# A change to a kernel

A Trainium2 kernel in Tile. Each change is traced through the code before it is run; then its result is given, and at the end why.

## The inputs

The reference program's inputs, by name, type and shape:

~~~text
x: float32 [2708, 512]
adj: float32 [2708, 2708]
L1_gnn_Wks: float32 [8, 512, 64]
L1_gnn_Wqs: float32 [8, 512, 64]
L1_gnn_Wvs: float32 [8, 512, 64]
L1_gnn_Wo: float32 [8, 64, 512]
L2_gnn_W1: float32 [512, 512]
L2_gnn_b1: float32 [512]
L2_gnn_W3: float32 [512, 512]
L2_gnn_b3: float32 [512]
L2_gnn_Wf: float32 [512, 512]
L2_gnn_bf: float32 [512]
L3_gnn_W: float32 [512, 512]
L3_gnn_b: float32 [512]
~~~

## The kernel

This version passes the check below. Parts that the changes do not touch are left out, as marked.

~~~python
from contextlib import ExitStack
from functools import partial
import concourse.bass as bass
import concourse.tile as tile
from concourse import mybir
from concourse.masks import make_identity
from concourse._compat import with_exitstack
FP = mybir.dt.float32
FR = mybir.dt.float32r
BF = mybir.dt.bfloat16
HF = mybir.dt.float16
U32 = mybir.dt.uint32
# ... lines 13 to 19 left out
P = 128
# ... lines 21 to 27 left out
DENSE = 6
LEAD = 3
CHUNKS = (0, 10, 9, 8, 7, 7, 7, 7, 6, 6, 6, 6, 6, 6, 6, 5, 6, 5, 5, 5, 5, 2)
# ... lines 31 to 50 left out
):
    nc = tc.nc
    N, D = x.shape
    H, _, DK = wk_d.shape
    NT = (N + P - 1) // P
# ... lines 56 to 64 left out
    NCL = max(CHUNKS[LEAD:])
    def rows(t):
        return min(P, N - t * P)
    def dense_of(m):
        return 0 if m == NT - 1 else DENSE
# ... lines 70 to 80 left out
    hidr = dram.tile([N + 1 - DENSE * P, D], FP, name="hidr")
# ... lines 82 to 89 left out
    GROUP, QUAD = 3, P // 4
    NGROUP = (NT + GROUP - 1) // GROUP
    BEHIND = DENSE * P
    WIDE, LOW = (N - BEHIND) // 4, BEHIND // 2
    assert WIDE * 4 == N - BEHIND and WIDE < BLK and LOW * 2 == BEHIND
    cnt_b = dram.tile([NGROUP + 1, P, WIDE], BF, name="cnt_b")
    cnt_l = dram.tile([NGROUP + 1, P, LOW], BF, name="cnt_l")
    rank_b = dram.tile([NGROUP, GROUP, 4 * WIDE + 1], HF, name="rank_b")
# ... lines 98 to 123 left out
    def norm(pool, xt, n, dst, func=AF.Identity):
# ... lines 125 to 135 left out
        return shifted.ins, nc.scalar.activation(
            dst[:n], xt[:n], func, scale=rstd[:n], bias=shift[:n]
        ).ins
# ... lines 139 to 154 left out
        nc.scalar.activation(lo, lo.bitcast(FP), AF.Copy, scale=-SHIFT)
# ... lines 156 to 172 left out
    ) as ps_y:
# ... lines 174 to 177 left out
        nc.gpsimd.dma_start(out=hidr[N - DENSE * P :], in_=zero)
# ... lines 179 to 185 left out
        for t, v in ((cnts, 0.0), (sums_sgn, 0.0), (ends, 0.0), (tiny, NORM_EPS * NORM_EPS)):
            nc.gpsimd.memset(t, v)
        for t in range(NT):
            nc.gpsimd.memset(caps[:, t : t + 1], float(CHUNKS[t] * P + 1))
        if TAIL:
            nc.gpsimd.memset(tops[:, NFULL, :], 0.0)
            nc.gpsimd.memset(tops[:, NFULL, 0:1], 2.0)
            nc.gpsimd.memset(at_top[:, NFULL, :], 0)
        def flags():
            score = wp.tile([P, NT, 2], FP, name="score", bufs=1)
            nc.vector.tensor_scalar(
                score, tops[:, :, 0:2], 1.0, MASK_SCALE, op0=ALU.subtract, op1=ALU.mult
            )
            nc.vector.tensor_tensor(bad[:, :NT], score[:, :, 1], score[:, :, 0], ALU.is_ge)
            nc.vector.tensor_tensor(
                bad[:, BAD_NEG : BAD_NEG + NT], sums_sgn, cnts, ALU.not_equal
            )
            nc.vector.tensor_tensor(bad[:, BAD_MANY : BAD_MANY + NT], ends, caps, ALU.is_gt)
        counts = hp.tile([P, GROUP, QUAD], BF, name="counts")
        nc.gpsimd.memset(counts, 0.0)
        for i in range(GROUP):
            nc.gpsimd.memset(counts[:, i, i : i + 1], 1.0)
        ahead_of = hp.tile([P, P], FP, name="ahead_of")
        nc.vector.memset(ahead_of, 0.0)
        for d in range(QUAD, P, QUAD):
            nc.vector.tensor_add(ahead_of[:, d:], ahead_of[:, d:], ident[:, : P - d])
        place_i = hp.tile([P, NCH], I32, name="place_i")
        nc.gpsimd.iota(place_i, pattern=[[P, NCH]], base=1, channel_multiplier=1)
        places = hp.tile([P, NCH], FP, name="places")
        nc.vector.tensor_copy(places, place_i)
        pending, pending_c = [], []
        def in_slab():
            return slabs.tile([P, N], FP, name="ar", bufs=3).bitcast(HF)
        def count(masks):
            ms = list(masks)
            r, g = len(ms), NGROUP if ms[0] == 0 else ms[0] // GROUP
            for num, w, first, dst in ((2, LOW, 0, cnt_l), (4, WIDE, BEHIND, cnt_b)):
                bank = ps_list.tile([P, BLK], FP, name="list")
                for b in range(num):
                    c0 = first + b * w
                    for i, m in enumerate(ms):
                        n = rows(m)
                        nc.tensor.matmul(
                            bank[b * QUAD : (b + 1) * QUAD, :w],
                            counts[:n, m % GROUP, :],
                            masks[m][:n, c0 : c0 + w],
                            start=(i == 0),
                            stop=(i == r - 1),
                        )
                k = num * QUAD
                t = hp.tile([P, w], BF, name=f"counts{num}")
                nc.scalar.copy(t[:k], bank[:k, :w])
                pending_c.append(
                    lambda t=t, k=k, dst=dst: nc.sync.dma_start(out=dst[g, :k], in_=t[:k])
                )
            return t
        def degrees():
            total = in_slab()[: (NGROUP + 1) * GROUP, :N].bitcast(BF)
            for g in range(NGROUP + 1):
                load_counts(g, GROUP, total[g * GROUP : (g + 1) * GROUP])
            deg = ps_list.tile([P, NT], FP, name="list")
            for t in range(NT):
                n = rows(t)
                nc.tensor.matmul(
                    deg[:n, t : t + 1],
                    total[:, t * P : t * P + n],
                    ones_b[: (NGROUP + 1) * GROUP],
                    start=True,
                    stop=True,
                )
            nc.vector.reciprocal(rdeg[:, :NFULL], deg[:, :NFULL])
            if TAIL:
                nc.vector.reciprocal(rdeg[:TAIL, NFULL:], deg[:TAIL, NFULL:])
        def load_counts(g, r, dst):
            for num, w, first, src in ((2, LOW, 0, cnt_l), (4, WIDE, BEHIND, cnt_b)):
                nc.sync.dma_start(
                    out=dst[:, first : first + num * w].rearrange("i (b w) -> i b w", b=num),
                    in_=src[g, : num * QUAD].rearrange("(b i) w -> i b w", b=num)[:r],
                )
        def rank_blocks(ms, last_block):
# ... lines 266 to 275 stand in the diff
            nc.vector.tensor_tensor_scan(rk, rk, rk, offs[:, 0:1], ALU.add, ALU.max)
            nc.vector.tensor_scalar_add(end, row_end[:, wide - 1 : wide], 1.0)
            for b in range(4):
                w = wide + b // 3
                nc.sync.dma_start(
                    out=rank_b[ms[0] // GROUP, : len(ms), b * wide : b * wide + w],
                    in_=row_end[b * QUAD : b * QUAD + len(ms), :w],
                )
        def rank_rows(ms):
            both = in_slab()
            m = ms[-1]
            r = m % GROUP + 1
            first = dense_of(m) * P
            total = both[QUAD : QUAD + r, :N].bitcast(BF)
            rank = both[:r, :N]
            load_counts(m // GROUP, r, total)
            nc.vector.tensor_scalar_min(rank[:, first:], total[:, first:], 1.0)
            nc.vector.tensor_tensor_scan(
                rank[:, first:], rank[:, first:], rank[:, first:], 0.0, ALU.add, ALU.max
            )
            nc.vector.tensor_scalar_add(both[:r, N : N + 1], rank[:, N - 1 : N], 1.0)
            nc.sync.dma_start(
                out=rank_b[m // GROUP, :r, : N - first + 1] if first else rank_l,
                in_=both[:r, first : N + 1],
            )
        ranks_of = {}
        def load_ranks(m):
            first = dense_of(m) * P
            num = N - first
            if first:
                ranks = slabs.tile([P, N + 1 - BEHIND], HF, name="ranks", bufs=2)
                q = m % GROUP
                row = rank_b[m // GROUP, q : q + 1, : num + 1]
            else:
                ranks, row = in_slab(), rank_l
            ranks = ranks[:, : num + 1]
            nc.sync.dma_start(out=ranks, in_=row.to_broadcast([P, num + 1]))
            ranks_of[m] = ranks
        def search(m):
            first = dense_of(m) * P
            num = N - first
            ranks = ranks_of.pop(m)
            end = ends[:, m : m + 1]
            nc.vector.tensor_copy(end, ranks[:, num : num + 1])
            want = wp.tile([P, NCH], FP, name="want")
            nc.vector.tensor_scalar(want, places, end, None, op0=ALU.min)
            for c0 in range(0, CHUNKS[m], 8):
                c = slice(c0, c0 + 8)
                at = wp.tile([P, 8], U32, name="found")
                nc.vector.max_index(at, want[:, c], ranks)
                nc.vector.tensor_scalar(
                    idx_g[:, m, c],
                    at,
                    float(N - first),
                    float(first),
                    op0=ALU.min,
                    op1=ALU.add,
                )
                nc.vector.tensor_scalar(
                    idx_a[:, m, c],
                    at,
                    float(N - 1 - first),
                    float(N // UNIT),
                    op0=ALU.min,
                    op1=ALU.mult,
                )
        NGG = NT - DENSE
        h0 = {}
        def load_h0(ts):
            for t in ts:
                h0[t] = hp.tile([P, D], FP, name=f"h{t}")
                nc.sync.dma_start(out=h0[t][: rows(t)], in_=x[span(t)])
        def norm_h0(ts):
            for t in ts:
                n = rows(t)
                norm(wp, h0[t], n, h0[t], AF.Relu)
                nc.gpsimd.dma_start(out=h0d[span(t)], in_=h0[t][:n])
        wv = wset.tile([P, H, NCD, DK], FP, name="wa0")
        wo = wset.tile([P, NCD, D], FP, name="wa1")
        def load_values():
# ... lines 356 to 378 left out
        def load_scores(last):
            for i, src in enumerate((wq_d, wk_d)):
# ... lines 381 to 386 left out
                scores.append(wqk)
# ... lines 388 to 400 left out
        FIRST = list(range(LEAD, LEAD + GROUP))
        ZERO = list(range(LEAD))
        LATE = FIRST + ZERO[1:]
        masks, row, slab = {}, {}, {}
# ... lines 405 to 414 left out
        def row_norm(m):
# ... lines 416 to 429 left out
            masks[m], row[m] = sgn, (rn, deg, cnt)
# ... lines 431 to 448 left out
        def gather_adj(m):
            n, num = rows(m), CHUNKS[m]
            for c0 in range(0, num, NCL):
                k = min(NCL, num - c0)
# ... lines 453 to 457 left out
                        in_=adj_units,
                        element_offset=dense_of(m) * P * N + m * P,
                        in_offset=bass.IndirectOffsetOnAxis(
                            ap=idx_a[:, m, c0 + c : c0 + c + 1], axis=0
                        ),
                    )
                if m < LEAD:
                    nc.gpsimd.dma_start(out=listed[m][:, c0 : c0 + k], in_=ac[:, :k, :n])
            gathers[m] = ac[:, :k, :n]
        def gather_rows(m):
            gs = []
            for c in range(CHUNKS[m]):
                g = hp.tile([P, D], FP, name=f"h{DENSE + gather_slot[0] % NGG}")
                gather_slot[0] += 1
                nc.gpsimd.indirect_dma_start(
                    out=g,
                    out_offset=None,
                    in_=h0d[:, :],
                    in_offset=bass.IndirectOffsetOnAxis(ap=idx_g[:, m, c : c + 1], axis=0),
                )
                gs.append(g)
            gathers[m] = gathers[m], gs
        PIECE0 = 6
        tiles_d = list(range(DENSE))
        tiles_r = list(range(DENSE, NFULL))
        in_order = [list(range(t, min(t + PIECE0, NFULL))) for t in range(0, NFULL, PIECE0)]
        dense_last = [tiles_r[i : i + PIECE0] for i in range(0, len(tiles_r), PIECE0)]
        if TAIL:
            in_order.append([NFULL])
            dense_last.append([NFULL])
        dense_last += [tiles_d[i : i + PIECE0] for i in range(0, DENSE, PIECE0)]
        blocks = {}
        def load_block(m, ts):
            n, k = rows(m), rows(ts[0])
            at = slabs.tile([P, PIECE0, P], FP, name="at", bufs=3)
            nc.sync.dma_start(
                out=at[:k, : len(ts), :n],
                in_=adj_t[
                    ts[0] * P : ts[0] * P + k * len(ts), m * P : m * P + n
                ].rearrange("(t p) m -> p t m", p=k),
            )
            return at, k
        def incidence(m):
            n = rows(m)
            rn = row[m][0]
            rb = ps_small.tile([P, P], FP, name="rb")
            nc.tensor.matmul(
                rb[:, :n], rn[:n].to_broadcast([n, P]), ident[:n, :n], start=True, stop=True
            )
            def add_head(inc, a, k, num):
                nc.vector.scalar_tensor_tensor(
                    inc,
                    a,
                    0.0,
                    rb[:k, :n].unsqueeze(1).to_broadcast([k, num, n]),
                    op0=ALU.is_gt,
                    op1=ALU.mult,
                )
                nc.vector.tensor_tensor(inc, inc, a, ALU.add)
            pairs = []
            if m >= LEAD:
                pieces = [tiles_d] if dense_of(m) else []
            else:
                pieces = in_order if m + 1 < LEAD else dense_last
            for ts in pieces:
                at, k = blocks.pop(m) if m in blocks else load_block(m, ts)
                d = (slice(0, k), slice(0, len(ts)), slice(0, n))
                inc = slabs.tile([P, PIECE0, P], FP, name="inc", bufs=3)
                add_head(inc[d], at[d], k, len(ts))
                pairs += [(inc[:k, i, :n], h0[t][:k]) for i, t in enumerate(ts)]
            if m >= LEAD:
                ac, gs = gathers.pop(m)
                pending.append(lambda: nc.sync.dma_start(out=listed[m], in_=ac))
                inc = slabs.tile([P, NCL, P], FP, name="incl")[:, : CHUNKS[m], :n]
                add_head(inc, ac, P, CHUNKS[m])
                nc.vector.tensor_tensor(
                    ac[:1, 0, :1], ac[:1, 0, :1], inc[:1, 0, :1], ALU.min
                )
                pairs += [(inc[:, c, :], g) for c, g in enumerate(gs)]
            return pairs
# ... lines 538 to 554 stand in the diff
                do_next()
                load_slab(t)
                if normed[0] + 1 < NT:
                    load_slab(order_n[normed[0] + 1])
                row_norm(t)
                row_sum(t)
                if t == 0 or t % GROUP == GROUP - 1 or t >= NT - 2:
# ... lines 562 to 568 stand in the diff
                        todo.extend(partial(search, k) for k in masks)
                        do_next(0)
                    masks.clear()
                if t in LATE:
                    slab.pop(t)
                else:
                    attended(t)
                normed[0] += 1
        def gathers_to(m):
            while near[0] <= min(m + 1, NT - 1) and near[0] in listable:
                gather_adj(near[0])
                near[0] += 1
            while far[0] <= min(m, near[0] - 1):
                gather_rows(far[0])
                far[0] += 1
        last_yo = [None]
        def after(m, hn):
            n = rows(m)
            if hn is not None:
                hTs[m] = wp.tile([P, NCD, P], FP, name="hT")
                transpose_relu(ps_tr, hn, n, hTs[m][:, :, :n])
                return
            hT = hTs.pop(m)
            yacc = ps_y.tile([P, D], FP, name="yacc")
            project(yacc, hT, n, wvo)
            yo = wp.tile([P, D], FP, name="yo")
            last_yo[0] = nc.scalar.copy(yo[:n], yacc[:n]).ins
            pending.append(
                lambda: nc.sync.dma_start(out=y[m * P : m * P + n], in_=yo[:n])
            )
        def load_x(m):
            n = rows(m)
            xs[m] = wp.tile([P, D], FP, name="xt", bufs=3)
            nc.sync.dma_start(out=xs[m][:n], in_=x[m * P : m * P + n])
        def store(m, xt):
            n = rows(m)
            pending.append(lambda: nc.sync.dma_start(out=x1[m][:n], in_=xt[:n]))
        def flush_counts():
            for issue in pending_c:
                issue()
            pending_c.clear()
        def flush():
            flush_counts()
            for issue in pending:
                issue()
            pending.clear()
        load_values()
        load_slab(0)
        load_h0(range(4))
        load_slab(FIRST[0])
        load_h0(range(4, 10))
        load_slab(FIRST[1])
        load_h0(range(10, NT))
        stats_to(0)
        norm_h0(range(4))
        incs, hns, xs, hTs = {0: incidence(0)}, {}, {}, {}
        stats_to(FIRST[0])
        wvo = value_weights()
        norm_h0(range(4, 10))
        stats_to(FIRST[1])
        norm_h0(range(10, 16))
        stats_to(FIRST[2])
        norm_h0(range(16, NT))
        gathers_to(LEAD)
        load_x(0)
        for m in range(NT):
            n = rows(m)
            if m + 1 < NT:
                load_x(m + 1)
# ... lines 638 to 657 stand in the diff
            xt = xs.pop(m)
            nc.vector.scalar_tensor_tensor(
                xt[:n], acc[:n], row.pop(m)[1][:n], xt[:n], op0=ALU.mult, op1=ALU.add
            )
            hns[m] = wp.tile([P, D], FP, name="hn")
# ... lines 663 to 669 stand in the diff
                degrees()
            for i, t in enumerate(LATE):
                if m == (NT - 8 + i if i < 2 else NT - 6 + i):
                    load_slab(t)
                if i < 2 and m == NT - 7 + i:
                    with tc.issue_after(last_v), tc.issue_after(last_s):
                        count_signs(t)
                        attended(t)
                if i == 2 and m == NT - 3:
                    with tc.issue_after(last_s):
                        count_signs(t)
            if m + 8 == NT + 1:
                todo.append(partial(rank_rows, list(range(1, LEAD))))
                todo.extend(partial(search, k) for k in range(1, LEAD))
            if m == NT // 2:
                load_scores(xt[:1, :1])
            if m == NT // 2 + 2:
                score_bound(xt[:1, :1])
            if m == NT - LEAD - 1:
                for t in range(1, LEAD):
                    gather_adj(t)
            if m == NT // 2 + 3:
                wr = load_w(wset, w1_d, "wr", lambda w: behind(w[:1, 0, :1], xt[:1, :1]))
            if m == NT // 2 + 5:
                w1 = split_w(
                    wset, wr, "wa", lambda w: behind(w[:1, :1], xt[:1, :1])
                )
                wr = load_w(wset, w3_d, "wr")
        flush()
        nc.vector.tensor_copy(idx[:, DENSE:], at_top[:, DENSE:, 0])
        after(NT - 2, None)
        after(NT - 1, hns.pop(NT - 1))
        after(NT - 1, None)
        flush()
        with tc.issue_after(last_v), tc.issue_after(last_yo[0]):
            for t in LATE[2:]:
                if t != LATE[2]:
                    count_signs(t)
                attended(t)
            nc.vector.tensor_copy(idx[:, :DENSE], at_top[:, :DENSE, 0])
            flags()
    wsetb = short.enter_context(tc.tile_pool(name="wsetb", bufs=1))
    gq = short.enter_context(tc.tile_pool(name="gq", bufs=1))
    gp = short.enter_context(tc.tile_pool(name="g", bufs=1))
    ap = short.enter_context(tc.tile_pool(name="ap", bufs=2))
    wp = short.enter_context(tc.tile_pool(name="wp", bufs=2))
    ps_a = short.enter_context(tc.tile_pool(name="ps_a", bufs=2, space=PSUM))
    ps_t = short.enter_context(tc.tile_pool(name="ps_t", bufs=2, space=PSUM))
    ps_p = short.enter_context(tc.tile_pool(name="ps_p", bufs=1, space=PSUM))
    NGG = 8
    NSLOT = NT - 2
    order_m = list(range(NFULL))
    if TAIL:
        order_m.insert(NFULL // 2, NFULL)
    order_2 = order_m[:1] + order_m[DENSE:] + order_m[1:DENSE]
    x3_last = dram.tile([P, D], FP, name="x3_last")
    idx_h = gp.tile([P, NT, NCA], U32, name="idx_h")
    NMARK = DENSE + NCA
    gather_slot = [0]
    def gathered():
        name = f"gg{gather_slot[0] % NGG}"
        gather_slot[0] += 1
        return gp.tile([P, D], FP, name=name)
    def sum_banks(dst, main, mixed, n):
        nc.scalar.activation(dst[:n], main[:n], AF.Copy, scale=1.0 - EPS12)
        nc.vector.scalar_tensor_tensor(
            dst[:n], mixed[:n], EPS12, dst[:n], op0=ALU.mult, op1=ALU.add
        )
    def sum_banks_scaled(dst, main, mixed, n):
        nc.scalar.activation(dst[:n], main[:n], AF.Copy, scale=SHIFT - 1.0)
        nc.vector.tensor_tensor(dst[:n], mixed[:n], dst[:n], ALU.add)
    def relu_parts(v, n):
        pt = ps_t.tile([P, NCD, P], FP, name="pt")
        for c in range(NCD):
            nc.tensor.transpose(pt[:, c, :n], v[:n, c * P : (c + 1) * P], ident[:n, :n])
        hi, lo, s = (
            wp.tile([P, NCD, P], FR, name=f"v_{part}") for part in ("hi", "lo", "s")
        )
        d = (slice(None), slice(None), slice(0, n))
        nc.scalar.activation(hi[d], pt[d], AF.Relu, scale=UP)
# ... lines 750 to 775 left out
    dense = [list(range(t, min(t + PIECE, DENSE))) for t in range(0, DENSE, PIECE)]
    others = [list(range(t, min(t + PIECE, NFULL))) for t in range(DENSE, NFULL, PIECE)]
    if TAIL:
        others.append([NFULL])
# ... lines 780 to 803 left out
    def aggregate(m, parts, shifted, gd, marked):
        n = rows(m)
        whole, num = dense_of(m), CHUNKS[m]
# ... lines 807 to 814 left out
        if num:
# ... lines 816 to 819 left out
        def whole_part(first_part, last_part):
            for ts in dense if dense_of(m) else []:
# ... lines 822 to 839 left out
                for i, t in enumerate(ts):
                    ghi, glo, gs_ = gs[i]
                    first, last = t == 0, t == DENSE - 1
# ... lines 843 to 848 left out
        def other_part(first_part, last_part):
            for ts in others:
                gs = [shifted(t) for t in ts]
                raw, k = load_piece(m, ts)
                for i, t in enumerate(ts):
                    nc.tensor.matmul(
# ... lines 855 to 857 left out
                        start=first_part and t == DENSE,
# ... lines 859 to 876 left out
        if marked:
            nc.sync.dma_start(out=nonzero[m], in_=nz[:, : whole + num, :n])
# ... lines 879 to 901 left out
    order_1 = list(range(DENSE, NT)) + list(range(DENSE))
# ... lines 903 to 979 left out
    def room():
# ... lines 981 to 985 left out
        for t in range(1, DENSE):
# ... lines 987 to 999 left out
        return wp.tile([P, NCD, P], FR, name=name).rearrange("p c k -> p (c k)")
    FULL = (0, 1, 2, 3)
    listed_h, marks, banks = {}, {}, {}
    def gather_h(m):
        whole, num = dense_of(m), CHUNKS[m]
        nz = marks[m] = ap.tile([P, NMARK, P], U8, name="nz", bufs=3)
        nc.sync.dma_start(out=nz[:, : whole + num, : rows(m)], in_=nonzero[m])
        gd, index = (hidr, idx_h) if whole else (hid, idx_g)
        listed_h[m] = gather(m, gd, [next(places_h) for _ in range(num)], index)
    def bank_h(m):
        if m not in banks:
            banks[m] = ps_a.tile([P, D], FP, name=("agg", "aggs")[len(opened) % 2])
            opened.append(m)
# ... lines 1013 to 1021 left out
    def whole_h(m, t0=0, t1=DENSE):
# ... lines 1023 to 1032 left out
    def listed_products(m):
        n = rows(m)
        whole, num = dense_of(m), CHUNKS[m]
        mask = ap.tile([P, NCA, P], FR, name="ac")[:, :num, :n]
        nc.scalar.copy(mask, marks[m][:, whole : whole + num, :n])
        for c, g in enumerate(listed_h.pop(m)):
            high = part_room()
            if m == order_3[0]:
                behind(high[:1, :1], halves[DENSE - 2][0][:1, :1].bitcast(FP))
# ... lines 1042 to 1055 left out
    def load_full():
        for i, t0 in enumerate(range(DENSE, NT, NCD)):
# ... lines 1058 to 1062 left out
    def full_steps():
        total = 2 * (DENSE + sum(map(len, others)))
# ... lines 1065 to 1069 left out
        for ts in dense + others:
            k = rows(ts[0])
            pairs = []
            for t in ts:
                if t < DENSE:
                    pairs.append(hidden(t))
                else:
                    hi = gq.tile([P, D], FR, name=f"gs{1 + slot % (DENSE - 1)}")
                    slot += 1
                    pairs.append(split_h(hi, full_h[t], k))
            for j, m in enumerate(FULL):
# ... lines 1081 to 1084 left out
                for i, pair in enumerate(pairs):
# ... lines 1086 to 1093 left out
    FIRST = 2
    for m in order_2:
# ... lines 1096 to 1099 left out
        if dense_of(m) and m not in FULL:
            nc.vector.tensor_scalar_add(
                idx_h[:, m, : CHUNKS[m]], idx_g[:, m, : CHUNKS[m]], float(-DENSE * P)
            )
        if m == order_2[-1]:
            for k in order_3[:FIRST]:
# ... lines 1106 to 1126 left out
        if m >= DENSE:
            r0 = (m - DENSE) * P
# ... lines 1129 to 1136 left out
    for k in order_3[:AHEAD]:
        if k not in marks:
            gather_h(k)
        whole_h(k, 0, DENSE - 1)
    for i, m in enumerate(order_3):
        listed_products(m)
        if i < AHEAD:
            whole_h(m, DENSE - 1)
# ... lines 1145 to 1165 left out
    with tc.If(general > 0):
        with tc.tile_pool(name="l0_g", bufs=2) as gp, tc.tile_pool(
            name="l0_gh", bufs=1
        ) as hp, tc.tile_pool(name="l0_gps", bufs=2, space=PSUM) as ps:
            hs = []
            for t in range(NT):
# ... lines 1172 to 1176 left out
                hs.append(h)
# ... lines 1178 to 1219 left out
        with tc.tile_pool(name="l1_qkv", bufs=1) as qkvp:
# ... lines 1221 to 1229 left out
            ) as ps_tr, tc.tile_pool(name="l1_pacc", bufs=4, space=PSUM) as ps_acc:
# ... lines 1231 to 1239 left out
                for b in range(NB):
# ... lines 1241 to 1252 left out
                    for dst, w, scale in ((kT, wk, None), (qT, wq, qk_scale)):
                        for oc in range(NCD):
# ... lines 1255 to 1263 left out
                            if scale is None:
# ... lines 1265 to 1276 left out
            ) as xp, tc.tile_pool(name="l1_st", bufs=4) as stp, tc.tile_pool(
# ... lines 1278 to 1280 left out
            ) as ps_o, tc.tile_pool(name="l1_y", bufs=1, space=PSUM) as ps_y:
                SW = 2 * BLK
                for m in range(NT):
# ... lines 1284 to 1291 left out
                    sums = stp.tile([P, H], FP, name="sums")
                    acc_o = ps_o.tile([P, D], FP, name="acc_o")
                    for h in range(H):
# ... lines 1295 to 1314 left out
                        nc.scalar.activation(
                            p[:n], p[:n], AF.Exp, bias=nmax[:n], accum_out=sums[:n, h : h + 1]
# ... lines 1317 to 1342 left out
                    nc.vector.reciprocal(rs[:n], sums[:n])
# ... lines 1344 to 1362 left out
        with ExitStack() as gen:
            atp = gen.enter_context(tc.tile_pool(name="at", bufs=2))
            wp = gen.enter_context(tc.tile_pool(name="wp", bufs=3))
# ... lines 1366 to 1385 left out
            groups = [list(range(t, min(t + GRP, NFULL))) for t in range(0, NFULL, GRP)]
            if TAIL:
                groups.append([NFULL])
# ... lines 1389 to 1406 left out
            def norm_project(xt, n, wmat, dst, bias=None):
# ... lines 1408 to 1413 left out
                if bias is None:
# ... lines 1415 to 1538 left out
def kernel(**inputs):
# ... lines 1540 to 1549 left out
    arrays, args = {}, []
    for name in _INS:
        a = _np.ascontiguousarray(given[name])
        arrays[f"in_{name}_dram"] = a
        args.append(nc.dram_tensor(f"in_{name}_dram", a.shape, _mybir.dt.from_np(a.dtype), kind="ExternalInput").ap())
    shape, dtype = given["x"].shape, _np.dtype("float32")
    args.append(nc.dram_tensor("out_0_dram", shape, _mybir.dt.from_np(dtype), kind="ExternalOutput").ap())
    with _tile.TileContext(nc) as tc:
        kernel_body(tc, *args)
    r = _run(nc, [arrays], core_ids=[0])
    return r.results[0]["out_0_dram"]
~~~

## The check

Each version is built for the chip and then run in the instruction-level simulator with its race detector on. The run must end, and the outputs must be finite and agree with the reference within bounds. A version can fail by a data race, a semaphore race, a deadlock, NaN or inf, wrong values, a read of memory that it has not written, or a refusal by the build. The simulator fills memory that was never written with NaN and refuses most reads of bytes that still belong to an earlier tile. Tile gives a tile its slot at its first write; tiles of one tag take their slots in the order in which the code first writes them, while other ready work may be reordered; a deadlock over slots is found when the kernel is built. The race detector takes semaphore waits and drains, with what follows from them, as order. Queue order serves between TensorE's matmuls and transposes, except in the row-tile case below; on another engine it does not order a compute instruction's write after an earlier compute instruction's read, whatever the distance. It also counts as data races, when nothing orders them, two engines on one PSUM bank and 32-partition quadrant, reads included; two matmuls from different row tiles of one tiling mode into one bank and quadrant; and two Pool instructions in which different Q7 cores both read or both write the same 16 partitions, the cores being counted from each operand's start partition. A wait on an engine's compute instruction covers its earlier compute instructions. Most reads of SBUF or PSUM bytes last written under another tensor's name are refused, padding included.

## Change 1, to the kernel above

~~~diff
--- before.py
+++ after.py
@@ -266,10 +266,15 @@
             wide = WIDE
             row_end = hp.tile([P, WIDE + 1], HF, name="rk")
             rk, end = row_end[:, :wide], row_end[:, wide : wide + 1]
-            sums, offs = (wp.tile([P, 1], FP, name=name) for name in ("sums", "offs"))
+            sums = wp.tile([P, 1], FP, name="sums")
             nc.vector.tensor_scalar(
                 rk, last_block, 1.0, None, op0=ALU.min, op1=ALU.add, accum_out=sums
             )
+            return partial(rank_rest, ms, row_end, sums)
+        def rank_rest(ms, row_end, sums):
+            wide = WIDE
+            rk, end = row_end[:, :wide], row_end[:, wide : wide + 1]
+            offs = wp.tile([P, 1], FP, name="offs")
             ahead = ps_list.tile([P, BLK], FP, name="list")
             nc.tensor.matmul(ahead[:, :1], ahead_of, sums, start=True, stop=True)
             nc.scalar.copy(offs, ahead[:, :1])
@@ -538,17 +543,26 @@
         order_n = ZERO[:1] + FIRST + ZERO[1:] + list(range(LEAD + GROUP, NT))
         normed, near, far = [0], [LEAD], [LEAD]
         listable = set()
-        todo = []
+        todo, first_of_sum = [], [None]
         def do_next(num=1):
+            if num and todo[num:] and todo[num].func is rank_rest:
+                num += 1
             for job in todo[:num]:
                 if job.func is search and job.args[0] not in ranks_of:
                     load_ranks(job.args[0])
-                job()
+                if job.func is rank_rest:
+                    with tc.issue_after(first_of_sum[0]):
+                        job()
+                else:
+                    job()
                 if job.func is search:
                     listable.add(job.args[0])
             del todo[:num]
-            if todo and todo[0].func is search and todo[0].args[0] not in ranks_of:
-                load_ranks(todo[0].args[0])
+            for job in todo[:2]:
+                if job.func is not search:
+                    break
+                if job.args[0] not in ranks_of:
+                    load_ranks(job.args[0])
         def stats_to(m):
             while normed[0] <= order_n.index(m):
                 t = order_n[normed[0]]
@@ -562,7 +576,11 @@
                     last_block = count(masks)
                     if t not in ZERO:
                         if dense_of(t):
-                            rank_blocks(list(masks), last_block)
+                            rest = rank_blocks(list(masks), last_block)
+                            if t == FIRST[-1]:
+                                rest()
+                            else:
+                                todo.append(rest)
                         else:
                             flush_counts()
                             todo.append(partial(rank_rows, list(masks)))
@@ -638,20 +656,21 @@
             if m + 2 < NT and m + 2 >= LEAD and dense_of(m + 2):
                 blocks[m + 2] = load_block(m + 2, tiles_d)
             flush()
-            if LEAD <= m + 1 < NT:
-                incs[m + 1] = incidence(m + 1)
             acc = ps_acc.tile([P, D], FP, name="acc")
             pairs = incs.pop(m)
             for i, (a, g) in enumerate(pairs):
                 product = nc.tensor.matmul(
                     acc[:n], a, g, start=(i == 0), stop=(i == len(pairs) - 1)
                 )
-                first_of_sum = first_of_sum if i else product.ins
+                first_of_sum[0] = first_of_sum[0] if i else product.ins
+                if i + 1 == min(DENSE, len(pairs)) and LEAD <= m + 1 < NT:
+                    with tc.issue_after(product.ins):
+                        incs[m + 1] = incidence(m + 1)
             if m + 1 < LEAD:
                 stats_to(m + 1)
                 incs[m + 1] = incidence(m + 1)
             if m > 1:
-                with tc.issue_after(first_of_sum):
+                with tc.issue_after(first_of_sum[0]):
                     after(m - 2, None)
             if m:
                 after(m - 1, hns.pop(m - 1))
@@ -663,7 +682,7 @@
             last_v, last_s = norm(wp, xt, n, hns[m])
             store(m, xt)
             if normed[0] == NT:
-                do_next(2 if NT - 8 < m < NT - 5 else 1)
+                do_next(2 if NT - 8 < m < NT - 4 else 1)
             stats_to(min(2 * m + 6, m + 8, NT - 1))
             gathers_to(m + 2)
             if m == NT - 4:
~~~

### Trace

1. The diff, hunk by hunk.
 - Hunk 1 cuts `rank_blocks` in two. The first half writes `rk` (`hp`) and `sums` (`wp`) and returns `partial(rank_rest, ms, row_end, sums)`. The rest takes `offs`, a `list` bank, the scan, `end` and the DMAs to `rank_b`.
 - Hunk 2 changes `do_next`: it can pull in a following `rank_rest`, wraps it in `issue_after(first_of_sum[0])`, and preloads ranks for up to two searches (tag `ranks`, bufs=2).
 - Hunk 3 runs the rest at once for t == 5 and queues it otherwise.
 - Hunk 4 moves `incidence(m + 1)` into the product loop under `issue_after(product.ins)` (tags `rb`, `inc`, `incl`, `at`) and makes `first_of_sum` a list cell.
 - Hunk 5 widens the double step to m < NT - 4.

2. Sizes. `caps` is filled for every t from the 22 `CHUNKS`, and N = 2708 fits the assert (WIDE = 485 < 512), so NT = 22 is taken. `order_n` is 0,3,4,5,1,2,6..21. Counting happens at t = 0,5,2,8,11,14,17,20,21. `stats_to` targets are 6, 8, 10, 11, ..., reaching 21 at m = 13.

3. Can `issue_after` receive None? `first_of_sum` starts as `[None]`. Before the loop only t = 0,3,4,5 run. For t = 5, `rest()` is called directly, outside any `issue_after`, and only searches enter `todo`. The first queued rest is at t = 8, in iteration m = 1, and it runs at t = 9 in m = 2. By then `first_of_sum[0] = ... product.ins` has run. The cell is an instruction at every use.

4. Is `rk` overwritten, or its slot demanded, before its rest has been written in code? If `hp` gives one slot, it is enough here that each rest precedes the next `rank_blocks`.
 - t = 8: `todo` = [rest, s6, s7, s8]. t = 9 runs rest, then ranks 6 and 7 are loaded. t = 10 runs s6, t = 11 runs s7.
 - Then `todo` = [s8, rest, s9, s10, s11]. At t = 12, `todo[1].func is rank_rest` makes num 2, so s8 and rest run. t = 13 runs s9, t = 14 runs s10.
 - The pattern repeats: t = 15, 18 and 21 each run a search and a rest. At t = 21 the rest of group 18..20 runs, and t = 21 itself takes the `rank_rows` branch.
 Every rest lies at least two steps before the next `rk`. `sums` has one allocation per group in the printed lines; any other use of that tag in `wp` is in lines left out.

5. Who writes what `rank_rest` reads? `rk` comes from the `tensor_scalar` over all 128 rows (k = 4·32), `sums` from its `accum_out`, `offs` from `nc.scalar.copy`. `end` is column 485, written by `tensor_scalar_add` before the b = 3 DMA of width 486. These are the same tile objects passed through the partial, so their dependencies are tracked. `last_block` is consumed in the first half, so the reused `counts4` tile is not read late.

6. Can a load of ranks precede its `rank_b` write? The preload loop breaks at the first job that is not a search. [s8, rest, s9] can load at most 8; [rr21, s21] loads nothing. At t = 5, `rest()` is written before `do_next(0)` loads 3 and 4. Each load of `rank_b` follows its write in code.

7. Do two preloads overfill `ranks` (bufs=2)? With 3 and 4 held, the next `do_next` runs s3 and then loads 5, whose slot comes from 3, already read by its search. At m = 15, num = 2 runs s19 and s20, both loaded at m = 14. `ranks_of` never holds more than two, so no load waits for a search written after it.

8. Are searches late for the gathers, now that a rest occupies a turn? `incidence(m + 1)` pops `gathers`, so at the end of iteration m the rows of m + 2 must exist, and `near` wants m + 3.
 - m = 0: s3, s4, s5 run; adjacency 3 is gathered. m = 1: adjacency 4, rows 3. m = 2: rest and s6; adjacency 5, rows 4.
 - m = 3: s7, wants 6. m = 4: s8. m = 8: s12, wants 11. m = 13: s17, wants 16.
 - m = 14: s18. m = 15: s19, s20. m = 16: rr21, s21, wants 19.
 No `gathers.pop` finds a missing key.

9. The LATE searches. At m = 15 [rr12, s1, s2] is appended behind rr21, s21. m = 16 runs rr21, s21. m = 17 (14 < 17 < 18) runs rr12 and s1 and preloads 2. m = 18 runs s2, before the `m == NT - LEAD - 1` block calls `gather_adj(1)` and `gather_adj(2)`. The indices are written before they are read; hunk 5 is what makes up for the extra turn.

10. The `ar` slots (bufs=3) around there. Code order is slab 3 (m = 14), slab 4 (15), both21 and ranks21 (16), both12 (17), total and slab 5 (18), slabs 1 and 2. `attended(3)` releases slab 3 at m = 15, so ranks21 has a slot; both12 finds both21 finished. Slab 4 is released at m = 16. No cycle forms.

11. The moved incidence. For m = 2 there are 22 pairs, so it fires at i = 5; for m = 20 there are 6 + 5 = 11, again i = 5. m = 21 has 2 pairs, but `m + 1 < NT` is false. Every m from 2 to 20 creates `incs[m + 1]` once; the `m + 1 < LEAD` branch covers 1 and 2.

12. Could the new edge close a cycle? `rb` of m + 1 now follows product 6 of m. Take m = 2: `inc` has three slots and five pieces, so piece 4 waits for products of piece 1. Those need nothing from `incidence(3)`. Its `inc` tile follows the five pieces in tag order, as it did before, and waits on later products that do not wait on it. For m ≥ 3, product 6 uses the dense `inc` of m, built one iteration earlier. `incl` of m + 1 is still first written while m's is live, the same two live tiles as before.

13. Does `rb` inside an open accumulation hurt `acc`? The Trainium skill's PSUM page says a `first_mm` clears bits over its own bank and the quadrants written. `rb` is a `ps_small` tile and `acc` a `ps_acc` tile, both live, so they occupy different banks and the sum in `acc` keeps its bits. The ranking matmul writes its own `list` bank, and its edge points to an earlier product.

14. Deferred closures. `pending.append(lambda: ... listed[m], in_=ac)` binds `incidence`'s own `m` and `ac`, and is flushed in the next iteration. `flush_counts` is untouched, so cnt tiles are stored before reuse.

15. Weighing. No step leaves a fault. The riskiest new access is the late read of `rk` and `sums` in `rank_rest`; it is closed by `if num and todo[num:] and todo[num].func is rank_rest: num += 1`, which runs it before the next `rank_blocks`. The unseen pool sizes leave a small doubt about a slot deadlock. The forecast is a pass.

Verdict before the run: it passes the check (chance of passing: 86 in 100).

### Result

The version passed the check.

## Why change 1 passed

A near version read memory that it had not written, or went out of bounds:

~~~text
RuntimeError: Attempt to read data for sbuf tensor idx_a_209 (id: 16) accessed memory that's uninitialized
~~~

From that version to this one:

~~~diff
--- before.py
+++ after.py
@@ -683,5 +683,5 @@
             store(m, xt)
             if normed[0] == NT:
-                do_next(2 if NT - 8 < m < NT - 5 else 1)
+                do_next(2 if NT - 8 < m < NT - 4 else 1)
             stats_to(min(2 * m + 6, m + 8, NT - 1))
             gathers_to(m + 2)
~~~

The easiest place to break is the order of `todo` near the end. `todo.append(rest)` gives the deferred ranking a turn. The first one, queued at t = 8, takes t = 9 alone, so searches then run one turn later. By hand: m = 14 runs search 18, m = 15 runs 19 and 20, and m = 16 runs `rank_rows` and search 21. That leaves `rank_rows` for 1 and 2, search 1 and search 2. At m = 18, `if m == NT - LEAD - 1` calls `gather_adj(1)` and `gather_adj(2)`, whose offsets are `idx_a[:, m, ...]`, written only by `search`.

With `m < NT - 4`, m = 17 takes two jobs, so search 2 runs at m = 18, before the gathers in the code. With `m < NT - 5`, m = 17 takes only `rank_rows`, m = 18 only search 1, and search 2 would come at m = 19. `gather_adj(2)` then reads a column not yet written. The near run's message names `idx_a` as uninitialized; that the column is 2 is likely, by this count. The rule comes from the check: a version can fail by a read of memory that it has not written. The old kernel, with no queued `rest`, ran search 1 at m = 17 and search 2 at m = 18 under `NT - 5`.

The trace in hindsight. Step 9 decided it: it traced both late searches ahead of the gathers and credited the widened double step. Step 15 ranked the `rk` and `sums` read as riskiest, while the near run failed at `idx_a`.

Step 7 is false in "both loaded at m = 14": at t = 21, in m = 13, the queue became 18, 19, 20, so ranks 18 and 19 were loaded there; only 20 was loaded at m = 14. Its limit of two still holds.

Step 2 took N = 2708 and steps 4 and 12 met pool sizes in left-out lines. The pass settles the slot deadlock doubt of step 15 for the build.

To carry over. When a change adds a job to a queue drained a fixed number per iteration, recount the turns to the last job and check that it still precedes, in code order, the hard-coded iteration that reads its result.
